# A change to a kernel

A Trainium2 kernel in raw Bass. Each change is traced through the code before it is run; then its result is given, and at the end why.

## The inputs

From the reference program:

~~~python
kernel_name = 'mk_seq_postln_d2_jaxref_r8_e1a34d'
~~~

The reference program's inputs, by name, type and shape:

~~~text
L0_attn_x: float32 [2, 512, 256]
L0_attn_Wq: float32 [256, 256]
L0_attn_Wk: float32 [256, 256]
L0_attn_Wv: float32 [256, 256]
L0_attn_Wo: float32 [256, 256]
L0_ffn_SU_ug: float32 [256]
L0_ffn_SU_dp: float32 [1024]
L0_ffn_Wscale_ug: float32 [2048]
L0_ffn_Wscale_dp: float32 [256]
L0_ffn_W_up: float32 [1024, 256]
L0_ffn_W_gate: float32 [1024, 256]
L0_ffn_W_down: float32 [256, 1024]
L1_attn_w_qkv: float32 [3072, 256]
L1_attn_w_out: float32 [256, 2048]
L1_attn_q_norm_w: float32 [64]
L1_attn_k_norm_w: float32 [64]
L1_ffn_w_gate: float32 [1024, 256]
L1_ffn_w_up: float32 [1024, 256]
L1_ffn_w_down: float32 [256, 1024]
~~~

## The kernel

This version passes the check below. Parts that the changes do not touch are left out, as marked.

~~~python
from contextlib import ExitStack
import numpy as np
import concourse.bass as bass
from concourse import mybir
ALU = mybir.AluOpType
ACT = mybir.ActivationFunctionType
AX = mybir.AxisListType
F32 = mybir.dt.float32
F32R = mybir.dt.float32r
BF16 = mybir.dt.bfloat16
P = 128
B, T, C = 2, 512, 256
KB = C // P
TT = T // P
LN_EPS = 1e-5
H0, HD0 = 16, 16
HG = 4
NHG = H0 // HG
ATTN_THRESHOLD, ATTN_EPS = -0.1, 1e-6
W0_AT = [0, 512, 896, 1152]
W0_COLS = 1280
INTER = 1024
NI = INTER // P
KV, REP, HD1 = 8, 4, 64
WIN = 64
NQ = T // WIN
GW = (REP + 1) * HD1
GV = GW + HD1
RMS_EPS = 1e-6
MASKED = -1e30
NIT = B * KV
SLOTS = 3
FLAG = 2
RING = 6
CHUNKS = ([("x", 0, "split", "dve"), ("w0", 0, "split", "dve"), ("sel", 0, "copy", "dve"),
# ... lines 36 to 38 left out
          + [("msk", 0, "copy", "dve"), ("eye", 0, "copy", "dve")]
          + [("qkv", g, "split", "pool") for g in range(KV)]
          + [("wout", i, "split", "pool") for i in range(NIT)]
          + [("ug1", c, "split", "pool") for c in range(4)]
          + [("down1", c, "split", "pool") for c in range(2)])
LOADS = [k for k, ch in enumerate(CHUNKS) if ch[2] != "tree"]
CHUNK_NO = {(name, c): k for k, (name, c, _, _) in enumerate(CHUNKS)}
CHUNK_COLS = {"x": 1024, "w0": 1024, "sel": 1024, "had": P, "down0": 1024, "ug0": 1024, "msk": 1024, "eye": P,
              "qkv": KB * GV, "wout": 512, "ug1": 1024, "down1": 1024}
def counted(k, wanted):
    return sum(1 for ch in CHUNKS[:k + 1] if wanted(ch))
def has(i):
    return 0 <= i < NIT
def program_steps():
# ... lines 53 to 91 left out
    for k in range(NIT + 5):
# ... lines 93 to 95 left out
        if k == KV + 5:
            s.append(("xt", 3, 0))
        if k >= 5 and (k - 5) % KV == KV - 1:
            s.append(("ln", 2, (k - 5) // KV))
        if k == NIT + 3:
# ... lines 101 to 111 left out
STEPS = program_steps()
def post_ln_two_layers(nc, dram, out):
    with ExitStack() as ctx:
        def sem(name):
            return ctx.enter_context(nc.semaphore(name))
        def place(scope, name, shape, dt):
            return scope.enter_context(nc.sbuf_tensor(name, [P] + shape, dt))
        def keep(name, shape, dt=F32):
            return place(ctx, name, shape, dt)
# ... lines 121 to 140 left out
        bias0 = keep("bias_threshold", [1])
        half = keep("minus_half", [REP * (REP + 1)])
        stats = keep("ln_stats", [TT, 6])
        mv = keep("ln_mean_var", [TT, 2])
# ... lines 145 to 157 left out
        with ExitStack() as s:
# ... lines 159 to 162 left out
            sq = place(s, "squares", [TT, GW], F32)
            qhl = place(s, "q_rows_high_low", [TT, REP, 2, HD1], F32R)
            khl = place(s, "k_rows_high_low", [TT, 2, 2, HD1], F32R)
            wol = place(s, "wout_low", [2, 2, C], F32R)
            end_b = nc.sbuf_base
# ... lines 168 to 183 left out
        base_c = nc.sbuf_base
        with ExitStack() as s:
            w0h = place(s, "w0_high", [2, KB, 512], F32R)
            w0l = place(s, "w0_low", [2, KB, 512], F32R)
            qkh = place(s, "qk0_high", [2, KB, T], F32R)
            qkl = place(s, "qk0_low", [2, KB, T], F32R)
            stk = place(s, "qk0_stacks", [2, 2, 2, T], F32R)
            vaug = place(s, "v0_and_ones", [TT, H0, 32], F32)
            osb = place(s, "out0_t", [T], F32)
            an = place(s, "out0_rows", [TT, C], F32)
            prep_at = (nc.sbuf_base - base_c) // 4
            ath = place(s, "out0_t_high", [KB, T], F32R)
            atl = place(s, "out0_t_low", [KB, T], F32R)
        with ExitStack() as s:
            place(s, "below_prep", [prep_at], F32)
            ph = place(s, "prep_high", [1024], F32R)
            pl = place(s, "prep_low", [1024], F32R)
        with ExitStack() as s:
            place(s, "below_ffn", [4096], F32)
            sg = place(s, "silu_gate", [2, T], F32)
            hf = place(s, "hidden", [2, T], F32)
            hh = place(s, "hidden_high", [3, T], F32R)
            hl = place(s, "hidden_low", [3, T], F32R)
        with ExitStack() as s:
            qst = place(s, "q_stack", [2, NQ, P], F32R)
            kst = place(s, "k_stack", [2, 2, T], F32R)
            v1 = place(s, "v1_rows", [5, 2, TT, HD1], F32)
            pr = place(s, "probs", [4, 4, P], F32)
            prt = place(s, "probs_t", [4, 512], F32)
            ah = place(s, "out1_t_high", [2, T], F32R)
            al = place(s, "out1_t_low", [2, T], F32R)
            woh = place(s, "wout_high", [2, 2, C], F32R)
            cos5 = place(s, "cos_weighted", [TT, GW], F32)
            sin5 = place(s, "sin_weighted", [TT, GW], F32)
            ctab = place(s, "cos_sin_table", [2, TT, HD1], F32)
            nw = place(s, "norm_weights", [2, GW], F32)
            ssq = place(s, "square_sums", [TT * (REP + 1)], F32)
            rr = place(s, "rms_inverse", [TT * (REP + 1)], F32)
            negm = place(s, "minus_max", [4, 4], F32)
            mx = place(s, "row_max", [4, 4], F32)
            psum1 = place(s, "prob_sums", [4, 4], F32)
            pinv = place(s, "prob_inverse", [4, 4], F32)
        ps = ctx.enter_context(nc.psum_tensor("psum", [P, 8, 512], F32))
        full = [sem(f"bank{i}_full") for i in range(8)]
        emptied_ = [sem(f"bank{i}_emptied") for i in range(8)]
        ch_in = [sem(f"chunk_in{i}") for i in range(SLOTS)]
        ch_hi = sem("chunk_high")
        ch_lo = {"dve": sem("chunk_low_dve"), "pool": sem("chunk_low_pool")}
        const_in = {name: sem("in_" + name) for name in
                    ("identity", "causal", "sign_ug", "sign_dp", "scale_ug", "scale_dp")}
        identr_set = sem("identity_r_set")
        scales_set = sem("scales_set")
        pair_done = sem("ug0_pair_done")
        rows_in = [sem(f"x_rows_in{b}") for b in range(B)]
        tree_in = sem("tree_in")
        tables_in = sem("tables_in")
        stored = sem("rows_stored")
        bias_set = sem("bias_set")
        vaug_zero = sem("v0_zeroed")
        vaug_set = sem("v0_ones_set")
        half_set = sem("minus_half_set")
        vlink = sem("dve_own_order")
        plink = sem("pool_own_order")
        ln_var = sem("ln_var_ready")
        ln_rstd = sem("ln_rstd_ready")
        xn_done = sem("x_rows_ready")
        hi_done = sem("high_of_bank")
        w_mask = sem("weights0_masked")
        tree_done = sem("tree_done")
        dn_hi = sem("down0_high_done")
        dn_lo = sem("down0_low_done")
        hh_done, hl_done = sem("hidden_high_done"), sem("hidden_low_done")
        tabs_done = sem("rope_tables_done")
        sq_done, ss_done, rr_done = sem("squares_done"), sem("square_sums_done"), sem("rms_inverse_done")
        sin_done, cos_done, rope_sum = sem("sin_part_done"), sem("cos_part_done"), sem("rope_sum_done")
        qn_done = sem("roped_done")
        rows_hi, rows_lo = sem("qk_rows_high"), sem("qk_rows_low")
        v1_done = sem("v1_done")
# ... lines 262 to 265 left out
        def chunk_wait(eng, key):
            k = CHUNK_NO[key]
            kind, low = CHUNKS[k][2:]
            if kind != "copy":
                eng.wait_ge(ch_hi, counted(k, lambda c: c[2] != "copy"))
            eng.wait_ge(ch_lo[low], counted(k, lambda c: c[3] == low))
        def emptied(eng, *keys):
            for key in keys:
                bank, n = job[key]
                eng.wait_ge(emptied_[bank], n + 1)
# ... lines 276 to 278 left out
        def _(pe):
            def claim(key, bank=None):
                if bank is None:
                    bank = ring_at[0] % RING
                    ring_at[0] += 1
                job[key] = (bank, fills[bank])
                if fills[bank]:
                    pe.wait_ge(emptied_[bank], fills[bank])
                fills[bank] += 1
                return ps[:, bank, :], full[bank]
            def three(o, a, b_, first, last, **kw):
                (ah_, al_), (bh_, bl_) = a, b_
                nc.tensor.matmul(o, ah_, bh_, start=first, stop=False, **kw)
                nc.tensor.matmul(o, ah_, bl_, start=False, stop=False, **kw)
                return nc.tensor.matmul(o, al_, bh_, start=False, stop=last, **kw)
            def x_ready(layer, b):
                if layer == 0:
                    chunk_wait(pe, ("x", b))
                else:
                    emptied(pe, *[("xt", layer, b, kb) for kb in range(KB)])
            def qk0(b):
                x_ready(0, b)
                chunk_wait(pe, ("w0", 0))
                for z in range(2):
                    for m in range(KB):
                        o, done = claim(("qk0", b, z, m))
                        for kb in range(KB):
                            at = z * C + m * P
                            mm = three(o, (w0h[:, 0, kb, at:at + P], w0l[:, 0, kb, at:at + P]),
                                       (xh[:, b, kb, :], xl[:, b, kb, :]), kb == 0, kb == KB - 1)
                        mm.then_inc(done, 1)
            def v0(b):
                chunk_wait(pe, ("w0", 1))
                for half_ in range(2):
                    o, done = claim(("v0", b, half_))
                    for t2 in range(2):
                        t = 2 * half_ + t2
                        for kb in range(KB):
                            mm = three(o[:, t2 * C:(t2 + 1) * C],
                                       (xh[:, b, kb, t * P:(t + 1) * P], xl[:, b, kb, t * P:(t + 1) * P]),
                                       (w0h[:, 1, kb, 0:C], w0l[:, 1, kb, 0:C]), kb == 0, kb == KB - 1)
                    mm.then_inc(done, 1)
# ... lines 321 to 357 left out
            def turn0(b, hg):
                emptied(pe, ("pv0", b, hg))
                pe.wait_ge(const_in["identity"], 16)
                o, done = claim(("turn0", b, hg), 7)
                for t in range(TT):
                    mm = nc.tensor.transpose(o[:, t * P:(t + 1) * P], osb[:, t * P:(t + 1) * P], ident[:])
                mm.then_inc(done, 1)
            def at0(b):
                emptied(pe, *[("turn0", b, hg) for hg in range(NHG)])
                for kb in range(KB):
                    o, done = claim(("at0", b, kb))
                    for t in range(TT):
                        mm = nc.tensor.transpose(o[:, t * P:(t + 1) * P], an[:, t, kb * P:(kb + 1) * P], ident[:])
                    mm.then_inc(done, 1)
# ... lines 372 to 382 left out
            def xt(layer, b):
                pe.wait_ge(xn_done, (layer - 1) * B + b + 1)
                for kb in range(KB):
                    o, done = claim(("xt", layer, b, kb))
                    for t in range(TT):
                        mm = nc.tensor.transpose(o[:, t * P:(t + 1) * P], xn[:, b * TT + t, kb * P:(kb + 1) * P],
                                                 ident[:])
                    mm.then_inc(done, 1)
            def prep_ug(c):
                chunk_wait(pe, ("ug0", c))
                for m in range(KB):
                    o, done = claim(("prep_ug", c, m))
                    nc.tensor.matmul(o, had[:], ph[:, m * 512:(m + 1) * 512], start=True, stop=False)
                    nc.tensor.matmul(o, had[:], pl[:, m * 512:(m + 1) * 512], start=False, stop=True).then_inc(done, 1)
            def prep_down(c):
                chunk_wait(pe, ("had", 0))
                chunk_wait(pe, ("down0", c))
                for m in range(2):
                    o, done = claim(("prep_down", c, m))
                    nc.tensor.matmul(o, had[:], ph[:, m * 512:(m + 1) * 512], start=True, stop=False)
                    nc.tensor.matmul(o, had[:], pl[:, m * 512:(m + 1) * 512], start=False,
                                     stop=True).then_inc(done, 1)
            acc = {}
            def ffn(layer, n):
# ... lines 407 to 422 left out
                if n >= FLAG:
# ... lines 424 to 433 left out
                    for t in range(TT):
                        o, done = acc[t // 2]
                        at = (i % 4) * C
                        mm = three(o[:, (t % 2) * C:(t % 2) * C + C],
                                   (hh[:, n % 3, t * P:(t + 1) * P], hl[:, n % 3, t * P:(t + 1) * P]),
                                   (dh[:, i // 4, at:at + C], dl[:, i // 4, at:at + C]),
                                   i == 0 and t % 2 == 0, i == NI - 1, skip_group_check=True)
                        if i == NI - 1 and t % 2:
                            mm.then_inc(done, 1)
            def proj1(k, t):
                b, g = divmod(k, KV)
                if t == 0:
                    if g == 0:
                        x_ready(2, b)
                    chunk_wait(pe, ("qkv", g))
                o, done = claim(("proj1", k, t))
                for kb in range(KB):
                    mm = three(o[:, 0:GV], (xh[:, b, kb, t * P:(t + 1) * P], xl[:, b, kb, t * P:(t + 1) * P]),
                               (qkvh[:, g, kb * GV:(kb + 1) * GV], qkvl[:, g, kb * GV:(kb + 1) * GV]),
                               kb == 0, kb == KB - 1)
                mm.then_inc(done, 1)
            def turned(o, rows):
                return nc.tensor.matmul(o, rows.rearrange("p a d -> p (a d)"), identr[:], start=True, stop=True)
            def turn1k(k, t2):
                if k == 0:
                    pe.wait_ge(identr_set, 1)
                pe.wait_ge(rows_hi, k + 1)
                pe.wait_ge(rows_lo, k + 1)
                o, done = claim(("turn1k", k, t2))
                for z in range(2):
                    for t in range(2):
                        mm = turned(o[:, z * 256 + t * P:z * 256 + (t + 1) * P], khl[:, 2 * t2 + t, z, :, :])
                mm.then_inc(done, 1)
            def turn1q(k, t):
                o, done = claim(("turn1q", k, t))
                for h in range(REP):
                    mm = turned(o[:, h * P:(h + 1) * P], qhl[:, t, h, :, :])
                mm.then_inc(done, 1)
            def scores1(k, c):
                chunk_wait(pe, ("eye", 0))
                o, done = claim(("scores1", k, c))
                emptied(pe, ("turn1q", k, c))
                if c == 0:
                    emptied(pe, ("turn1k", k, 0), ("turn1k", k, 1))
                nc.tensor.matmul(o, eye2[0:64, :], wmask[0:64, 0 if c == 0 else 1, :], start=True, stop=False,
                                 skip_group_check=True)
                for q2 in range(2):
                    qb = 2 * c + q2
                    k0 = max(0, (qb - 1) * WIN)
                    k1 = (qb + 1) * WIN
                    for hp in range(2):
                        at = (2 * q2 + hp) * P + P - (k1 - k0)
                        for z in range(2):
                            mm = nc.tensor.matmul(o[:, at:at + k1 - k0], qst[:, hp, qb, :], kst[:, k % 2, z, k0:k1],
                                                  start=False, stop=z == 1, skip_group_check=True)
                mm.then_inc(done, 1)
            def turn_p(k, c):
                pe.wait_ge(pr_done, 4 * k + c + 1)
                o, done = claim(("turn1p", k, c))
                for q in range(4):
                    mm = nc.tensor.transpose(o[:, q * P:(q + 1) * P], pr[:, c, q, :], ident[:])
                mm.then_inc(done, 1)
            def pv1(k, half_):
                pe.wait_ge(v1_done, k + 1)
                o, done = claim(("pv1", k, half_))
                emptied(pe, ("turn1p", k, 2 * half_), ("turn1p", k, 2 * half_ + 1))
                for c2 in range(2):
                    pv = prt[:, 2 * half_ + c2, :].rearrange("p (qb hp h w) -> p qb hp h w", qb=2, hp=2, h=2)
                    for q2 in range(2):
                        for h2 in range(2):
                            at = (2 * c2 + q2) * P
                            mm = nc.tensor.matmul(o[64 * h2:64 * h2 + 64, at:at + P],
                                                  v1[:, k % 5, 1 - q2, 2 * half_ + c2, :],
                                                  pv[:, q2, :, h2, :], start=True, stop=True)
                mm.then_inc(done, 1)
            acc1 = {}
            def out1(k, half_):
                b, g = divmod(k, KV)
                if g == 0:
                    acc1[half_] = claim(("y", 2, b, half_), 6 + half_)
                chunk_wait(pe, ("wout", k))
                emptied(pe, ("pv1", k, half_))
                o, done = acc1[half_]
                for t2 in range(2):
                    t = 2 * half_ + t2
                    for hp in range(2):
                        mm = three(o[:, t2 * C:(t2 + 1) * C],
                                   (ah[:, hp, t * P:(t + 1) * P], al[:, hp, t * P:(t + 1) * P]),
                                   (woh[:, k % 2, hp, :], wol[:, k % 2, hp, :]),
                                   g == 0 and hp == 0 and t2 == 0, g == KV - 1 and hp == 1,
                                   skip_group_check=True)
                if g == KV - 1:
                    mm.then_inc(done, 1)
            def attn1(k):
                for j in range(4):
                    if has(k - 4):
                        scores1(k - 4, j)
                    if j and has(k - 3):
                        if j == 1:
                            turn1k(k - 3, 0)
                            turn1k(k - 3, 1)
                        for t in ((0,), (1, 2), (3,))[j - 1]:
                            turn1q(k - 3, t)
                    if j < 2 and has(k - 5):
                        turn_p(k - 5, j + 2)
                    if j >= 2 and has(k - 4):
                        turn_p(k - 4, j - 2)
                    if has(k - 5):
                        (pv1, out1)[j % 2](k - 5, j // 2)
                    if has(k):
                        proj1(k, j)
            do = dict(qk0=qk0, v0=v0, stack0=stack0, scores0=scores0, pv0=pv0, turn0=turn0, at0=at0, wo0=wo0, xt=xt,
                      prep_ug=prep_ug, prep_down=prep_down, ffn=ffn, attn1=attn1)
            for step, *args in STEPS:
                if step in do:
                    do[step](*args)
        def take(eng, key):
            bank, n = job[key]
            eng.wait_ge(full[bank], n + 1)
            return ps[:, bank, :], emptied_[bank]
        def filled(eng, key):
            bank, n = job[key]
            eng.wait_ge(full[bank], n + 1)
        def raw_chunk(eng, k):
            n = LOADS.index(k)
            eng.wait_ge(ch_in[n % SLOTS], 16 * (n // SLOTS + 1))
            return raw[:, n % SLOTS, 0:CHUNK_COLS[CHUNKS[k][0]]]
        def chunk_target(name, c):
            if name == "x":
                return [a[:, c].rearrange("p k t -> p (k t)") for a in (xh, xl)]
            if name == "w0":
                return [a[:, c].rearrange("p k t -> p (k t)") for a in (w0h, w0l)]
            if name in ("ug0", "down0"):
                return [ph[:], pl[:]]
            if name == "wout":
                return [a[:, c % 2].rearrange("p k t -> p (k t)") for a in (woh, wol)]
            return [a[:, c, :] for a in {"qkv": (qkvh, qkvl), "ug1": (ug1h, ug1l), "down1": (dn1h, dn1l)}[name]]
        def to_qst(o, t):
            dst = qst[:, :, 2 * t:2 * t + 2, :].rearrange("p hp q (h w) -> p hp h q w", h=2)
            return dst, o.rearrange("p (hp h q w) -> p hp h q w", hp=2, h=2, q=2)
        @block.sync
        def _(sp):
            def load_chunk(n):
                k = LOADS[n]
                name, c = CHUNKS[k][:2]
                if n >= SLOTS:
                    chunk_wait(sp, CHUNKS[LOADS[n - SLOTS]][:2])
                sp.dma_start(raw[:, n % SLOTS, 0:CHUNK_COLS[name]],
                             dram[name][:, c % KV if name == "wout" else c, :]).then_inc(ch_in[n % SLOTS], 16)
            def load_const(tile, name):
                sp.dma_start(tile[:], dram[name]).then_inc(const_in[name], 16)
# ... lines 585 to 595 left out
            for n in range(SLOTS + 2, len(LOADS)):
                if CHUNKS[LOADS[n]][0] == "msk":
                    chunk_wait(sp, ("ug0", 3))
                    sp.dma_start(xn[:, TT:, :], dram["x_rows"][:, TT:, :]).then_inc(rows_in[1], 16)
                    filled(sp, ("y", 0, B - 1, 1))
                    sp.dma_start(ctab[:], dram["cos_sin"]).then_inc(tables_in, 16)
                    sp.dma_start(nw[:], dram["norm_w"]).then_inc(tables_in, 16)
# ... lines 603 to 608 left out
        def _(act):
            def high(key, dst, **scale):
                o, _ = take(act, key)
                hi_no[key] = len(hi_no) + 1
                if scale:
                    nc.scalar.activation(dst, o, ACT.Copy, **scale).then_inc(hi_done, 1)
                else:
                    nc.scalar.copy(dst, o).then_inc(hi_done, 1)
# ... lines 617 to 630 left out
            def qk0(b):
                for z in range(2):
                    for m in range(KB):
                        high(("qk0", b, z, m), qkh[:, z, m, :])
            def v0(b):
                act.wait_ge(vaug_zero, 1)
                for half_ in range(2):
                    o, done = take(act, ("v0", b, half_))
                    nc.scalar.copy(vaug[:, 2 * half_:2 * half_ + 2, :, 0:HD0],
                                   o.rearrange("p (t h d) -> p t h d", t=2, h=H0)).then_inc(done, 1)
            def stack0(b, hg):
                for j2 in range(2):
                    o, done = take(act, ("stack0", b, hg, 0, j2))
                    nc.scalar.copy(stk[:, hg % 2, 0, j2, :], o).then_inc(done, 1)
            def scores0(b, hg):
                act.wait_ge(bias_set, 1)
                for part in range(3):
                    at, w = [(0, 512), (512, 384), (896, 384)][part]
                    for h4 in (0, 2):
                        o, done = take(act, ("scores0", b, hg, part, h4))
                        nc.scalar.activation(wt[:, hg % 2, h4, at:at + w], o[:, 0:w], ACT.Relu,
                                             bias=bias0[:]).then_inc(done, 1)
            def pv0(b, hg):
                o, done = take(act, ("pv0", b, hg))
                n = b * NHG + hg
                if n:
                    filled(act, ("turn0",) + divmod(n - 1, NHG))
                nc.scalar.copy(osb[:], o).then_inc(done, 1)
            def at0(b):
                for kb in range(KB):
                    high(("at0", b, kb), ath[:, kb, :])
            def xt(layer, b):
                for kb in range(KB):
                    high(("xt", layer, b, kb), xh[:, b, kb, :])
            def prep_ug(c):
                act.wait_ge(const_in["sign_ug"], 16)
                for m in range(KB):
                    high(("prep_ug", c, m), ug0h[:, c, m * 512:(m + 1) * 512], scale=sign_ug[:, m:m + 1])
            def prep_down(c):
                for m in range(2):
                    emptied(act, ("prep_down", c, m))
                    nc.scalar.copy(dn0h[:, c, m * 512:(m + 1) * 512], dtmp[:]).then_inc(dn_hi, 1)
# ... lines 673 to 685 left out
            def proj1(k, t):
                o, done = take(act, ("proj1", k, t))
                nc.scalar.copy(qraw[:, k % 2, t, :], o[:, 0:GV]).then_inc(done, 1)
            def squares(k):
                for t in range(TT):
                    emptied(act, ("proj1", k, t))
                if k:
                    act.wait_ge(ss_done, k)
                nc.scalar.activation(sq[:], qraw[:, k % 2, :, 0:GW], ACT.Square).then_inc(sq_done, 1)
            def turn1k(k, t2):
                o, done = take(act, ("turn1k", k, t2))
                nc.scalar.copy(kst[:, k % 2, :, t2 * 256:(t2 + 1) * 256],
                               o.rearrange("p (z t) -> p z t", z=2)).then_inc(done, 1)
            def turn1q(k, t):
                o, done = take(act, ("turn1q", k, t))
                nc.scalar.copy(*to_qst(o, t)).then_inc(done, 1)
            def exps(k, c):
                o, done = take(act, ("scores1", k, c))
                act.wait_ge(mx_done, 4 * k + c + 1)
                for q in range(4):
                    e = nc.scalar.activation(pr[:, c, q, :], o[:, q * P:(q + 1) * P], ACT.Exp,
                                             bias=negm[:, c, q:q + 1], scale=float(HD1) ** -0.5,
                                             accum_out=psum1[:, c, q:q + 1])
                e.then_inc(done, 1)
            def rows_high(k):
                act.wait_ge(qn_done, k + 1)
                nc.scalar.copy(qhl[:, :, :, 0, :], qn[:, :, 0:REP * HD1].rearrange("p t (h d) -> p t h d", h=REP))
                nc.scalar.copy(khl[:, :, 0, :, :],
                               qn[:, :, REP * HD1:GW].rearrange("p t (a d) -> p t a d", a=1).to_broadcast(
                                   [P, TT, 2, HD1])).then_inc(rows_hi, 1)
            def turn_p(k, c):
                o, done = take(act, ("turn1p", k, c))
                nc.scalar.copy(prt[:, c, :], o).then_inc(done, 1)
            def pv1(k, half_):
                o, _ = take(act, ("pv1", k, half_))
                hi_no[("pv1", k, half_)] = len(hi_no) + 1
                nc.scalar.copy(ah[:, :, half_ * 256:(half_ + 1) * 256].rearrange("p hp (q w) -> p q hp w", q=4),
                               o.rearrange("p (q hp w) -> p q hp w", q=4, hp=2)).then_inc(hi_done, 1)
            def attn1(k):
                for j in range(4):
                    if j == 0 and has(k - 1):
                        squares(k - 1)
                    if j == 1 and has(k - 3):
                        turn1k(k - 3, 0)
                    if has(k - 4):
                        exps(k - 4, j)
                    if j in (1, 2) and has(k - 3):
                        turn1q(k - 3, (0, 2)[j - 1])
                    if j == 0 and has(k - 5):
                        turn_p(k - 5, 2)
                    if j == 2 and has(k - 4):
                        turn_p(k - 4, 0)
                    if j % 2 == 0 and has(k - 5):
                        pv1(k - 5, j // 2)
                    if j == 3 and has(k - 4):
                        chunk(("wout", k - 4))
                    if has(k):
                        if j == 0 and k >= 2:
                            act.wait_ge(cos_done, k - 1)
                            act.wait_ge(sin_done, k - 1)
                            act.wait_ge(v1_done, k - 1)
                        proj1(k, j)
                    if j == 3 and has(k - 2):
                        if k >= 3:
                            filled(act, ("turn1q", k - 3, 3))
                        rows_high(k - 2)
            do = dict(chunk=chunk, qk0=qk0, v0=v0, stack0=stack0, scores0=scores0, pv0=pv0, at0=at0, xt=xt,
                      prep_ug=prep_ug, prep_down=prep_down, ffn=ffn, attn1=attn1)
            for step, *args in STEPS:
                if step in do:
                    do[step](*args)
        @block.vector
        def _(dve):
            links = [0]
            def link(ins):
                links[0] += 1
                ins.then_inc(vlink, 1)
                dve.wait_ge(vlink, links[0])
            def low(key, dst, hi, o=None):
                o_, done = take(dve, key)
                dve.wait_ge(hi_done, hi_no[key])
                nc.vector.tensor_tensor(dst, o_ if o is None else o(o_), hi.bitcast(F32), ALU.subtract).then_inc(
                    done, 1)
            def chunk(key):
                k = CHUNK_NO[key]
                name, c, kind, lo = CHUNKS[k]
                if lo != "dve":
                    return
                if kind == "tree":
                    dve.wait_ge(tree_done, 1)
                    r = tree[:, 1, 4 * c:4 * c + 4, :].rearrange("p a b -> p (a b)")
                else:
                    r = raw_chunk(dve, k)
                if kind == "pair":
                    if c:
                        dve.wait_ge(ch_hi, counted(k - 1, lambda x: x[2] != "copy"))
                    else:
                        dve.wait_ge(dn_lo, 4)
                    nc.vector.tensor_tensor(pair[:, 0:512], r[:, 0:512], r[:, 512:1024], ALU.add)
                    nc.vector.tensor_tensor(pair[:, 512:1024], r[:, 0:512], r[:, 512:1024], ALU.subtract).then_inc(
                        pair_done, 1)
                    dve.wait_ge(pair_done, c + 1)
                    r = pair[:]
# ... lines 789 to 801 left out
            def qk0(b):
                for z in range(2):
                    for m in range(KB):
                        low(("qk0", b, z, m), qkl[:, z, m, :], qkh[:, z, m, :])
            def stack0(b, hg):
                for j2 in range(2):
                    o, done = take(dve, ("stack0", b, hg, 1, j2))
                    nc.vector.tensor_copy(stk[:, hg % 2, 1, j2, :], o).then_inc(done, 1)
            def scores0(b, hg):
                for part in range(3):
                    at, w = [(0, 512), (512, 384), (896, 384)][part]
                    for h4 in (1, 3):
                        o, done = take(dve, ("scores0", b, hg, part, h4))
                        nc.vector.tensor_scalar(wt[:, hg % 2, h4, at:at + w], o[:, 0:w], -ATTN_THRESHOLD, 0.0,
                                                ALU.add, ALU.max).then_inc(done, 1)
            def turn0(b, hg):
                o, done = take(dve, ("turn0", b, hg))
                ov = o.rearrange("p (t h w) -> p t h w", t=TT, h=HG)
                link(nc.vector.tensor_scalar(rs0[:], ov[:, :, :, HD0], ATTN_EPS, None, ALU.add))
                link(nc.vector.reciprocal(ri0[:], rs0[:]))
                nc.vector.tensor_tensor(
                    an[:, :, 64 * hg:64 * hg + 64].rearrange("p t (h d) -> p t h d", h=HG), ov[:, :, :, 0:HD0],
                    ri0[:].rearrange("p t (h a) -> p t h a", a=1).to_broadcast([P, TT, HG, HD0]),
                    ALU.mult).then_inc(done, 1)
            def at0(b):
                for kb in range(KB):
                    low(("at0", b, kb), atl[:, kb, :], ath[:, kb, :])
            def xt(layer, b):
                for kb in range(KB):
                    low(("xt", layer, b, kb), xl[:, b, kb, :], xh[:, b, kb, :])
            def ln(layer, b):
                if layer == 0:
                    dve.wait_ge(rows_in[b], 16)
                for half_ in range(2):
                    o, done = take(dve, ("y", layer, b, half_))
                    at = b * TT + 2 * half_
                    nc.vector.tensor_tensor(xn[:, at:at + 2, :], o.rearrange("p (t c) -> p t c", t=2),
                                            xn[:, at:at + 2, :], ALU.add).then_inc(done, 1)
                    emptied(dve, ("y", layer, b, half_))
                    nc.vector.bn_stats(stats[:, 2 * half_, :], xn[:, at, :])
                    link(nc.vector.bn_stats(stats[:, 2 * half_ + 1, :], xn[:, at + 1, :]))
                    for t in (2 * half_, 2 * half_ + 1):
                        last = nc.vector.bn_aggr(mv[:, t, :], stats[:, t, :])
# ... lines 845 to 847 left out
                for t in range(TT):
                    at = b * TT + t
                    last = nc.vector.tensor_scalar(xn[:, at, :], xn[:, at, :], mv[:, t, 0:1], rstd[:, t:t + 1],
                                                   ALU.subtract, ALU.mult)
                last.then_inc(xn_done, 1)
            def prep_ug(c):
                dve.wait_ge(const_in["sign_ug"], 16)
                for m in range(KB):
                    key = ("prep_ug", c, m)
                    o, done = take(dve, key)
                    dve.wait_ge(hi_done, hi_no[key])
                    cols = slice(m * 512, (m + 1) * 512)
                    nc.vector.scalar_tensor_tensor(out=ug0l[:, c, cols], in0=o, scalar=sign_ug[:, m:m + 1],
                                                   in1=ug0h[:, c, cols].bitcast(F32), op0=ALU.mult,
                                                   op1=ALU.subtract).then_inc(done, 1)
            def prep_down(c):
                dve.wait_ge(const_in["sign_dp"], 16)
                dve.wait_ge(scales_set, 1)
                for m in range(2):
# ... lines 867 to 869 left out
                    for j in range(2):
                        i = 4 * c + 2 * m + j
                        last = nc.vector.scalar_tensor_tensor(
                            out=dtmp[:, j * C:(j + 1) * C], in0=o[:, j * C:(j + 1) * C], scalar=sign_dp[:, i:i + 1],
                            in1=scale_dp[:], op0=ALU.mult, op1=ALU.mult)
                    last.then_inc(done, 1)
            def ffn(layer, n):
                if n >= B * NI:
                    return
                i, nn = n % NI, layer * B * NI + n
                o, done = take(dve, ("ffn", layer, n, 0))
                emptied(dve, ("ffn", layer, n, 1))
                sc = scale_ug[:, i:i + 1] if layer == 0 else 1.0
                nc.vector.scalar_tensor_tensor(out=hf[:, n % 2, :], in0=o, scalar=sc, in1=sg[:, n % 2, :],
                                               op0=ALU.mult, op1=ALU.mult).then_inc(done, 1)
                dve.wait_ge(hh_done, nn + 1)
                nc.vector.tensor_tensor(hl[:, n % 3, :], hf[:, n % 2, :], hh[:, n % 3, :].bitcast(F32),
                                        ALU.subtract).then_inc(hl_done, 1)
            def rope_tables():
                dve.wait_ge(tables_in, 32)
                for z, tab in enumerate((cos5, sin5)):
                    for t in range(TT):
                        last = nc.vector.tensor_tensor(
                            tab[:, t, :].rearrange("p (h d) -> p h d", h=REP + 1),
                            nw[:, z, :].rearrange("p (h d) -> p h d", h=REP + 1),
                            ctab[:, z, t, :].rearrange("p (a d) -> p a d", a=1).to_broadcast([P, REP + 1, HD1]),
                            ALU.mult)
                last.then_inc(tabs_done, 1)
            def values1(k):
                slot, r = k % 5, qraw[:, k % 2]
                for t in range(TT):
                    emptied(dve, ("proj1", k, t))
                if k < 5:
                    nc.vector.memset(v1[0:HD1, slot, 1, 0, :], 0.0)
                nc.vector.tensor_copy(v1[:, slot, 0, :, :], r[:, :, GW:GV])
                nc.vector.tensor_copy(v1[0:64, slot, 1, 1:TT, :], r[64:128, 0:TT - 1, GW:GV])
                nc.vector.tensor_copy(v1[64:128, slot, 1, :, :], r[0:64, :, GW:GV]).then_inc(v1_done, 1)
            def cosines(k):
                if k:
                    dve.wait_ge(qn_done, k)
                for t in range(TT):
                    emptied(dve, ("proj1", k, t))
                if k == 0:
                    dve.wait_ge(tabs_done, 1)
                nc.vector.tensor_tensor(rot1[:], qraw[:, k % 2, :, 0:GW], cos5[:], ALU.mult).then_inc(cos_done, 1)
            def square_sums(k):
                dve.wait_ge(sq_done, k + 1)
                if k:
                    dve.wait_ge(rr_done, k)
                nc.vector.tensor_reduce(ssq[:].rearrange("p (t h) -> p t h", t=TT),
                                        sq[:].rearrange("p t (h d) -> p t h d", d=HD1), AX.X, ALU.add).then_inc(
                                            ss_done, 1)
            def normed(k):
                dve.wait_ge(rope_sum, k + 1)
                dve.wait_ge(rr_done, k + 1)
                if k:
                    dve.wait_ge(rows_lo, k)
                nc.vector.tensor_tensor(
                    qn[:].rearrange("p t (h d) -> p t h d", d=HD1), rot1[:].rearrange("p t (h d) -> p t h d", d=HD1),
                    rr[:].rearrange("p (t h a) -> p t h a", t=TT, a=1).to_broadcast([P, TT, REP + 1, HD1]),
                    ALU.mult).then_inc(qn_done, 1)
            def turn1k(k, t2):
                o, done = take(dve, ("turn1k", k, t2))
                nc.vector.tensor_copy(kst[:, k % 2, :, t2 * 256:(t2 + 1) * 256],
                                      o.rearrange("p (z t) -> p z t", z=2)).then_inc(done, 1)
            def turn1q(k, t):
                o, done = take(dve, ("turn1q", k, t))
                nc.vector.tensor_copy(*to_qst(o, t)).then_inc(done, 1)
            def probs(k, c):
                emptied(dve, ("scores1", k, c))
                link(nc.vector.reciprocal(pinv[:, c, :], psum1[:, c, :]))
                nc.vector.tensor_tensor(pr[:, c], pr[:, c],
                                        pinv[:, c, :].rearrange("p (q a) -> p q a", a=1).to_broadcast([P, 4, P]),
                                        ALU.mult).then_inc(pr_done, 1)
            def maxima(k, c):
                o, done = take(dve, ("scores1", k, c))
                link(nc.vector.tensor_reduce(mx[:, c, :], o.rearrange("p (q w) -> p q w", q=4), AX.X, ALU.max))
                nc.vector.tensor_scalar(negm[:, c, :], mx[:, c, :], -float(HD1) ** -0.5, None,
                                        ALU.mult).then_inc(mx_done, 1)
            def turn_p(k, c):
                o, done = take(dve, ("turn1p", k, c))
                nc.vector.tensor_copy(prt[:, c, :], o).then_inc(done, 1)
            def pv1(k, half_):
                cols = slice(half_ * 256, (half_ + 1) * 256)
                low(("pv1", k, half_), al[:, :, cols].rearrange("p hp (q w) -> p q hp w", q=4),
                    ah[:, :, cols].rearrange("p hp (q w) -> p q hp w", q=4),
                    lambda o: o.rearrange("p (q hp w) -> p q hp w", q=4, hp=2))
            def attn1(k):
                for j in range(4):
                    if has(k - 4):
                        maxima(k - 4, j)
                    if j == 0 and has(k - 5):
                        probs(k - 5, 3)
                    if j and has(k - 4):
                        probs(k - 4, j - 1)
                    if j == 1 and has(k - 3):
                        turn1k(k - 3, 1)
                    if j in (2, 3) and has(k - 3):
                        turn1q(k - 3, (1, 3)[j - 2])
                    if j == 1 and has(k - 5):
                        turn_p(k - 5, 3)
                    if j == 3 and has(k - 4):
                        turn_p(k - 4, 1)
                    if j % 2 == 0 and has(k - 5):
                        pv1(k - 5, j // 2)
                    if j == 0 and has(k - 1):
                        square_sums(k - 1)
                    if j == 1 and has(k - 2):
                        normed(k - 2)
                    if j == 2 and has(k - 1):
                        cosines(k - 1)
                    if j == 3 and has(k - 1):
                        values1(k - 1)
            do = dict(chunk=chunk, qk0=qk0, stack0=stack0, scores0=scores0, turn0=turn0, at0=at0, xt=xt, ln=ln,
                      prep_ug=prep_ug, prep_down=prep_down, ffn=ffn, rope_tables=rope_tables, attn1=attn1)
            nc.vector.memset(bias0[:], -ATTN_THRESHOLD).then_inc(bias_set, 1)
            nc.vector.memset(vaug[:], 0.0).then_inc(vaug_zero, 1)
            dve.wait_ge(vaug_zero, 1)
            nc.vector.memset(vaug[:, :, :, HD0:HD0 + 1], 1.0).then_inc(vaug_set, 1)
            def tree_step():
                for name in ("identity", "scale_ug", "scale_dp"):
                    dve.wait_ge(const_in[name], 16)
                nc.vector.tensor_copy(identr[:], ident[:]).then_inc(identr_set, 1)
                nc.vector.tensor_scalar(scale_ug[:], scale_ug[:], float(C) ** -0.5, None, ALU.mult)
                nc.vector.tensor_scalar(scale_dp[:], scale_dp[:], float(INTER) ** -0.5, None,
                                        ALU.mult).then_inc(scales_set, 1)
            do["tree"] = tree_step
            for step, *args in STEPS:
                if step in do:
                    do[step](*args)
        @block.gpsimd
        def _(pool):
            links = [0]
            def link(ins):
                links[0] += 1
                ins.then_inc(plink, 1)
                pool.wait_ge(plink, links[0])
            def tree_step():
                pool.wait_ge(tree_in, 16)
                for n, st in enumerate((4, 2, 1)):
                    a = tree[:, n % 2].rearrange("p (g z s) c -> p g z (s c)", z=2, s=st)
                    o = tree[:, 1 - n % 2].rearrange("p (g z s) c -> p g z (s c)", z=2, s=st)
                    nc.gpsimd.tensor_tensor(o[:, :, 0, :], a[:, :, 0, :], a[:, :, 1, :], ALU.add)
                    last = nc.gpsimd.tensor_tensor(o[:, :, 1, :], a[:, :, 0, :], a[:, :, 1, :], ALU.subtract)
                    if st > 1:
                        link(last)
                last.then_inc(tree_done, 1)
            def chunk(key):
                k = CHUNK_NO[key]
                name, c, kind, lo = CHUNKS[k]
                if lo != "pool":
                    return
                hi, dst = chunk_target(name, c)
                r = raw_chunk(pool, k)
                pool.wait_ge(ch_hi, counted(k, lambda x: x[2] != "copy"))
                nc.gpsimd.tensor_tensor(dst, r, hi.bitcast(F32), ALU.subtract).then_inc(ch_lo["pool"], 1)
            def scores0(b, hg):
                if b + hg == 0:
                    pool.wait_ge(const_in["causal"], 16)
                for kb in range(TT):
                    if kb < 3:
                        emptied(pool, *[("scores0", b, hg, kb, h4) for h4 in range(HG)])
                    w = wt[:, hg % 2, :, W0_AT[kb]:W0_AT[kb] + P]
                    nc.gpsimd.tensor_tensor(
                        w, w, tri[:].rearrange("p (a q) -> p a q", a=1).to_broadcast([P, HG, P]),
                        ALU.mult).then_inc(w_mask, 1)
            def prep_down(c):
                for m in range(2):
                    cols = slice(m * 512, (m + 1) * 512)
                    pool.wait_ge(dn_hi, 2 * c + m + 1)
                    nc.gpsimd.tensor_tensor(dn0l[:, c, cols], dtmp[:], dn0h[:, c, cols].bitcast(F32),
                                            ALU.subtract).then_inc(dn_lo, 1)
            def ln(layer, b):
                pool.wait_ge(ln_var, layer * B + b + 1)
                link(nc.gpsimd.tensor_scalar(var_eps[:], mv[:, :, 1], LN_EPS, None, ALU.add))
                nc.gpsimd.tensor_tensor(rstd[:], var_eps[:], half[:, 0:TT], ALU.pow).then_inc(ln_rstd, 1)
            def rows_low(k):
                pool.wait_ge(rows_hi, k + 1)
                nc.gpsimd.tensor_tensor(qhl[:, :, :, 1, :],
                                        qn[:, :, 0:REP * HD1].rearrange("p t (h d) -> p t h d", h=REP),
                                        qhl[:, :, :, 0, :].bitcast(F32), ALU.subtract)
                nc.gpsimd.tensor_tensor(khl[:, :, 1, :, :],
                                        qn[:, :, REP * HD1:GW].rearrange("p t (a d) -> p t a d", a=1).to_broadcast(
                                            [P, TT, 2, HD1]),
                                        khl[:, :, 0, :, :].bitcast(F32), ALU.subtract).then_inc(rows_lo, 1)
            def sines(k):
                for t in range(TT):
                    emptied(pool, ("proj1", k, t))
                if k:
                    pool.wait_ge(rope_sum, k)
                else:
                    pool.wait_ge(tabs_done, 1)
                rv = qraw[:, k % 2, :, 0:GW].rearrange("p t (h z d) -> p t h z d", h=REP + 1, z=2)
                sv = sin5[:].rearrange("p t (h z d) -> p t h z d", h=REP + 1, z=2)
                ov = rot2[:].rearrange("p t (h z d) -> p t h z d", h=REP + 1, z=2)
                for z in range(2):
                    last = nc.gpsimd.tensor_tensor(ov[:, :, :, z, :], rv[:, :, :, 1 - z, :], sv[:, :, :, z, :], ALU.mult)
                last.then_inc(sin_done, 1)
            def rms_inverses(k):
                pool.wait_ge(ss_done, k + 1)
                if k:
                    pool.wait_ge(qn_done, k)
                link(nc.gpsimd.tensor_scalar(rr[:], ssq[:], 1.0 / HD1, RMS_EPS, ALU.mult, ALU.add))
                nc.gpsimd.tensor_tensor(rr[:], rr[:], half[:], ALU.pow).then_inc(rr_done, 1)
            def rope_sums(k):
                pool.wait_ge(cos_done, k + 1)
                pool.wait_ge(sin_done, k + 1)
                nc.gpsimd.tensor_tensor(rot1[:], rot1[:], rot2[:], ALU.add).then_inc(rope_sum, 1)
            def attn1(k):
                if has(k - 3):
                    rows_low(k - 3)
                if has(k - 1):
                    sines(k - 1)
                    rms_inverses(k - 1)
                    rope_sums(k - 1)
                if has(k - 4):
                    chunk(("wout", k - 4))
            do = dict(tree=tree_step, chunk=chunk, scores0=scores0, prep_down=prep_down, ln=ln, attn1=attn1)
            nc.gpsimd.memset(half[:], -0.5).then_inc(half_set, 1)
            pool.wait_ge(half_set, 1)
            for step, *args in STEPS:
                if step in do:
                    do[step](*args)
def constants():
    f = np.float32
    p = np.arange(P)
    had = np.array([[(-1.0) ** bin(i & j).count("1") for j in range(P)] for i in range(P)], f)
    sel = np.zeros((P, 2, 4, 2, P), f)
    for j in range(4):
        for par in range(2):
            for copy in range(4):
                for i in range(HD0):
                    row, col = HD0 * (2 * j + par) + i, 64 * par + HD0 * copy + i
                    sel[row, 0, j, copy % 2, col] = 1.0
                    sel[row, 1, j, copy // 2, col] = float(HD0) ** -0.5
    q, j = np.arange(WIN)[:, None], np.arange(P)[None, :]
    near = (j > q) & (j <= q + WIN)
    plain = np.where(near, 0.0, MASKED).astype(f)
    first = np.where(near & (j >= WIN), 0.0, MASKED).astype(f)
    msk = np.zeros((P, 1, 1024), f)
    msk[:WIN, 0] = np.concatenate([first, first] + [plain] * 6, axis=1)
    eye = np.zeros((P, 1, P), f)
    eye[:WIN, 0] = np.concatenate([np.eye(WIN, dtype=f)] * 2, axis=1)
    inv = (f(1.0) / f(10000.0) ** (np.arange(0, HD1, 2, dtype=f) / f(HD1))).astype(f)
    ang = np.arange(T, dtype=f)[:, None] * inv[None, :]
    emb = np.concatenate([ang, ang], axis=-1)
    sign = np.where(np.arange(HD1) < HD1 // 2, f(-1.0), f(1.0))
    tab = np.stack([np.cos(emb), np.sin(emb) * sign])
    return {
# ... lines 1119 to 1123 left out
        "eye": eye,
        "cos_sin": np.ascontiguousarray(tab.reshape(2, TT, P, HD1).transpose(2, 0, 1, 3)).astype(f),
    }
def kernel(L0_attn_x, L0_attn_Wq, L0_attn_Wk, L0_attn_Wv, L0_attn_Wo, L0_ffn_SU_ug, L0_ffn_SU_dp, L0_ffn_Wscale_ug,
# ... lines 1128 to 1132 left out
    def k_rows(w):
        w = a(w).T
        return w.reshape(w.shape[0] // P, P, w.shape[1]).transpose(1, 0, 2)
    def up_gate(up, gate):
        w = np.stack([k_rows(up), k_rows(gate)], axis=2)
        w = w.reshape(P, KB, 2, 4, 2, P).transpose(0, 3, 1, 4, 2, 5)
        return w.reshape(P, 4, 1024)
    nq, nk = KV * REP * HD1, KV * HD1
    qkv = k_rows(L1_attn_w_qkv)
    qkv = np.concatenate([qkv[:, :, :nq].reshape(P, KB, KV, REP * HD1),
                          qkv[:, :, nq:nq + nk].reshape(P, KB, KV, HD1),
                          qkv[:, :, nq + nk:].reshape(P, KB, KV, HD1)], axis=3)
    w0 = np.stack([np.concatenate([k_rows(L0_attn_Wq), k_rows(L0_attn_Wk)], axis=2),
                   np.concatenate([k_rows(L0_attn_Wv), k_rows(L0_attn_Wo)], axis=2)], axis=1)
    qw, kw = a(L1_attn_q_norm_w), a(L1_attn_k_norm_w)
    qr, kr = np.roll(qw, HD1 // 2), np.roll(kw, HD1 // 2)
    norm_w = np.stack([np.concatenate([qw] * REP + [kw]), np.concatenate([qr] * REP + [kr])])
    x = a(L0_attn_x)
    arrays = dict(constants())
# ... lines 1152 to 1169 left out
    for name, v in arrays.items():
        v = np.ascontiguousarray(v)
        feed["in_" + name] = v
        dram[name] = nc.dram_tensor("in_" + name, v.shape, mybir.dt.from_np(v.dtype), kind="ExternalInput").ap()
    out = nc.dram_tensor("out", (B, T, C), F32, kind="ExternalOutput").ap()
# ... lines 1175 to 1178 left out
~~~

## The check

Each version is built for the chip and then run in the instruction-level simulator with its race detector on. The run must end, and the outputs must be finite and agree with the reference within bounds. A version can fail by a data race, a semaphore race, a deadlock, NaN or inf, wrong values, a read of memory that it has not written, or a refusal by the build. The simulator fills memory that was never written with NaN and refuses most reads of bytes that still belong to an earlier tile. The race detector takes semaphore waits and drains, with what follows from them, as order. Queue order serves between TensorE's matmuls and transposes, except in the row-tile case below; on another engine it does not order a compute instruction's write after an earlier compute instruction's read, whatever the distance. It also counts as data races, when nothing orders them, two engines on one PSUM bank and 32-partition quadrant, reads included; two matmuls from different row tiles of one tiling mode into one bank and quadrant; and two Pool instructions in which different Q7 cores both read or both write the same 16 partitions, the cores being counted from each operand's start partition. A wait on an engine's compute instruction covers its earlier compute instructions. Most reads of SBUF or PSUM bytes last written under another tensor's name are refused, padding included.

## Change 1, to the kernel above

~~~diff
--- before.py
+++ after.py
@@ -218,7 +218,7 @@
             ctab = place(s, "cos_sin_table", [2, TT, HD1], F32)
             nw = place(s, "norm_weights", [2, GW], F32)
             ssq = place(s, "square_sums", [TT * (REP + 1)], F32)
-            rr = place(s, "rms_inverse", [TT * (REP + 1)], F32)
+            rr = place(s, "rms_inverse", [2, TT * (REP + 1)], F32)
             negm = place(s, "minus_max", [4, 4], F32)
             mx = place(s, "row_max", [4, 4], F32)
             psum1 = place(s, "prob_sums", [4, 4], F32)
@@ -528,11 +528,11 @@
                 for j in range(4):
                     if has(k - 4):
                         scores1(k - 4, j)
+                    if j == 1 and has(k - 3):
+                        turn1k(k - 3, 0)
+                        turn1k(k - 3, 1)
                     if j and has(k - 3):
-                        if j == 1:
-                            turn1k(k - 3, 0)
-                            turn1k(k - 3, 1)
-                        for t in ((0,), (1, 2), (3,))[j - 1]:
+                        for t in ((0, 1), (2,), (3,))[j - 1]:
                             turn1q(k - 3, t)
                     if j < 2 and has(k - 5):
                         turn_p(k - 5, j + 2)
@@ -727,10 +727,14 @@
                         squares(k - 1)
                     if j == 1 and has(k - 3):
                         turn1k(k - 3, 0)
+                    if j == 3 and has(k - 2):
+                        if k >= 3:
+                            filled(act, ("turn1q", k - 3, 3))
+                        rows_high(k - 2)
                     if has(k - 4):
                         exps(k - 4, j)
                     if j in (1, 2) and has(k - 3):
-                        turn1q(k - 3, (0, 2)[j - 1])
+                        turn1q(k - 3, 2 * j - 2)
                     if j == 0 and has(k - 5):
                         turn_p(k - 5, 2)
                     if j == 2 and has(k - 4):
@@ -745,10 +749,6 @@
                             act.wait_ge(sin_done, k - 1)
                             act.wait_ge(v1_done, k - 1)
                         proj1(k, j)
-                    if j == 3 and has(k - 2):
-                        if k >= 3:
-                            filled(act, ("turn1q", k - 3, 3))
-                        rows_high(k - 2)
             do = dict(chunk=chunk, qk0=qk0, v0=v0, stack0=stack0, scores0=scores0, pv0=pv0, at0=at0, xt=xt,
                       prep_ug=prep_ug, prep_down=prep_down, ffn=ffn, attn1=attn1)
             for step, *args in STEPS:
@@ -926,7 +926,7 @@
                     dve.wait_ge(rows_lo, k)
                 nc.vector.tensor_tensor(
                     qn[:].rearrange("p t (h d) -> p t h d", d=HD1), rot1[:].rearrange("p t (h d) -> p t h d", d=HD1),
-                    rr[:].rearrange("p (t h a) -> p t h a", t=TT, a=1).to_broadcast([P, TT, REP + 1, HD1]),
+                    rr[:, k % 2, :].rearrange("p (t h a) -> p t h a", t=TT, a=1).to_broadcast([P, TT, REP + 1, HD1]),
                     ALU.mult).then_inc(qn_done, 1)
             def turn1k(k, t2):
                 o, done = take(dve, ("turn1k", k, t2))
@@ -964,8 +964,8 @@
                         probs(k - 4, j - 1)
                     if j == 1 and has(k - 3):
                         turn1k(k - 3, 1)
-                    if j in (2, 3) and has(k - 3):
-                        turn1q(k - 3, (1, 3)[j - 2])
+                    if j in (1, 3) and has(k - 3):
+                        turn1q(k - 3, j)
                     if j == 1 and has(k - 5):
                         turn_p(k - 5, 3)
                     if j == 3 and has(k - 4):
@@ -1067,10 +1067,11 @@
                 last.then_inc(sin_done, 1)
             def rms_inverses(k):
                 pool.wait_ge(ss_done, k + 1)
-                if k:
-                    pool.wait_ge(qn_done, k)
-                link(nc.gpsimd.tensor_scalar(rr[:], ssq[:], 1.0 / HD1, RMS_EPS, ALU.mult, ALU.add))
-                nc.gpsimd.tensor_tensor(rr[:], rr[:], half[:], ALU.pow).then_inc(rr_done, 1)
+                if k >= 2:
+                    pool.wait_ge(qn_done, k - 1)
+                r = rr[:, k % 2, :]
+                link(nc.gpsimd.tensor_scalar(r, ssq[:], 1.0 / HD1, RMS_EPS, ALU.mult, ALU.add))
+                nc.gpsimd.tensor_tensor(r, r, half[:], ALU.pow).then_inc(rr_done, 1)
             def rope_sums(k):
                 pool.wait_ge(cos_done, k + 1)
                 pool.wait_ge(sin_done, k + 1)
~~~

### Trace

1. Hunks in order.
 - `rr` goes from `[20]` to `[2, 20]` floats, which shifts `negm`, `mx`, `psum1` and `pinv`.
 - PE: `turn1q(k-3, 1)` moves from j=2 to j=1. The order of `turn1k` is kept.
 - ACT: `rows_high(k-2)` with its `filled` wait goes ahead of `exps(k-4, 3)` at j=3 (hunks 3 and 4). The `turn1q` index `2*j-2` still gives t=0 and t=2.
 - DVE: `normed` reads `rr[:, k % 2, :]`.
 - DVE: `turn1q` t=1 moves to j=1, and t=3 stays at j=3.
 - Pool: `rms_inverses` writes slot `k % 2` and waits `qn_done >= k-1` from k=2, where it waited `qn_done >= k`.

2. Space and overlay. The last scope sums to 8192+8192+10240+8192+8192+4096+4096+4096+5120+5120+2048+2560 = 70144 bytes, then `ssq` 80, `rr` 160 and four small tiles at 64 each: 70560. The layer-0 scope is 8192·4+16384+8192+2048+4096 = 63488, plus `ath` and `atl` at 8192: 71680. The peak of the overlay therefore does not move. The shifted tiles stay within bytes formerly of `pl` and `atl` (67584 to 71680).

3. Are the new bytes written under their name before a read? `rr[:, 0, :]` is written by `rms_inverses(0)` and read by `normed(0)` after `rr_done >= 1`; slot 1 likewise with k=1 and `rr_done >= 2`. `mx`, `negm`, `psum1` and `pinv` are each written for column c before their read. Older readers of `pl` and `atl` are PE matmuls issued before `proj1`, and the pool write waits `ss_done`, which follows `sq_done`, which follows `emptied proj1`, which follows PE. Closed.

4. Shapes. `r` is [P, 20], as are `ssq[:]` and `half[:]` (REP·(REP+1) = 20). In `normed`, "p (t h a)" with t=4, a=1 gives h=5. All operands are in SBUF, legal for Pool.

5. Is slot reuse of `rr` safe with the weaker wait? k=0 writes slot 0 and k=1 writes slot 1, neither with an earlier reader. k=2 writes slot 0 and waits `qn_done >= 1`, which is `normed(0)`, its last reader. k=15 waits `qn_done >= 14`, which is `normed(13)`. Pool's own earlier `pow` on the slot is also covered, since `normed(k-2)` itself waited `rr_done >= k-1`. The `link` orders the first op before `pow`.

6. Did the removed `qn_done >= k` protect anything else on Pool? The next writer is `rope_sums(k)`, overwriting `rot1`, which `normed(k-1)` reads. It waits `cos_done >= k+1`, and `cosines(k)` has `dve.wait_ge(qn_done, k)`. `rot2` is guarded by `rope_sum`. `ssq` is rewritten only after `rr_done >= k`. `rows_low` waits `rows_hi`, behind `qn_done`. Nothing is left uncovered.

7. `qst` has one buffer. Does the early `turn1q(k-3, 1)` overwrite blocks 2 and 3 while `scores1(k-4, 1)` reads them? PE at j=1 issues `scores1(k-4, 1)` first, then `turn1k` twice, then `turn1q` 0 and 1. DVE takes `full` of `turn1q(k-3, 1)`, and a wait on a PE instruction covers earlier ones; the Trainium skill says matmuls complete in program order. t=0, 2 and 3 also follow their scores. `scores1(k-3, c)` waits `emptied turn1q`. Sound.

8. Ring claims of a full trip, numbered: s0 0, tp2 1, pv0 2, pr0 3, s1 4, tk0 5, tk1 6, tq0 7, tq1 8, tp3 9, pr1 10, s2 11, tq2 12, tp0 13, pv1 14, pr2 15, s3 16, tq3 17, tp1 18, pr3 19. Each claim needs the one six earlier emptied: 5 needs old 19 (ACT j=3), 6 needs s0 (ACT j=0), 7 needs tp2 (ACT j=0), 8 needs pv0 (DVE j=0), 9 needs pr0 (ACT j=0), 10 needs s1 (ACT j=1), 11 needs tk0 (ACT j=1), 12 needs tk1 (DVE j=1), 13 needs tq0 (ACT j=1), 14 needs tq1 (DVE j=1), 15 needs tp3 (DVE j=1), 16 needs pr1 (ACT j=1), 17 needs s2 (ACT j=2). In the next trip, 0 needs pv1 (DVE j=2), 2 needs s3 and 3 needs tq3. All are released earlier by a consumer that does not wait on the claimant.

9. Does ACT block for ever at j=3 in `filled(act, ("turn1q", k - 3, 3))`, now ahead of `exps(k-4, 3)`? PE reaches claim 17 using releases up to ACT j=2 and DVE j=1. `turn_p(k-4, 0)` needs `probs(k-4, 0)`, DVE j=1, after `exps(k-4, 0)`. The release of s3 is first needed by claim 2 of the next trip, after tq3. No cycle.

10. `rows_high` also waits `qn_done >= k-1`, from `normed(k-2)` at DVE j=1. That needs `rr_done` and `rope_sum` from Pool's trip k-1, and `rows_lo >= k-2` from `rows_low(k-3)`, which waits ACT's previous trip. DVE before it needs in this trip only PE claims up to 9 and ACT's `squares`, `exps` 0 and `pv1` copy at j=0; from Pool it needs the `rr_done` of trip k-1. No cycle. DVE then needs `exps(k-4, 3)` only for `probs` in the next trip.

11. Short trips. k=3 claims: pr0 0, tk0 1, tk1 2, tq0 3, tq1 4, pr1 5, tq2 6, pr2 7, tq3 8; tq3 needs tk1, DVE j=1. k=4: tq3 is 13 and needs 7, pr1, ACT j=1; s3 at 12 needs 6, tq1, DVE j=1. k=16 and 17 (no proj): tq3 is 14 and needs 8, tp3, DVE j=1. k=2 has no `filled` wait and no older rows. In k=18, `has(16)` is false, so `rows_high` does not run. Steps interleaved by `program_steps` are partly left out, yet whole steps sit between these trips in the same order on all engines.

12. Does the earlier `rows_high(k-2)` hit a live `qhl` or `khl`? `filled` on tq3 covers `turn1k(k-3)` and `turn1q(k-3)`, and those waited `rows_lo`, so Pool's read of the high part is done. `qn` is written again only after `rows_lo`. The exp buffers are untouched: `exps(k-4, 3)` writes `pr[:, 3]` after s3 is full, behind tp3 on PE. ACT `chunk` of wout keeps its place.

13. PSUM sharing: `maxima` reads a scores bank first and `exps` waits `mx_done`; the two `turn1k` banks and the `turn1q` banks have one reader each. The per-bank counts keep one increment per fill.

14. Weighing: no fault found. The riskiest new access is Pool's write of `rr[:, k % 2, :]` before `normed(k-1)` has run, closed by `pool.wait_ge(qn_done, k - 1)` with the slot parity. The riskiest reordering, `rows_high` before `exps`, is closed by the ring count in step 9. The forecast is a pass.

Verdict before the run: it passes the check (chance of passing: 93 in 100).

### Result

The version passed the check.

## Why change 1 passed

A near version failed with a data race:

~~~text
RaceCondition: Single-core race (core 0)
WRITE(q_stack) without proper synchronization with prior op READ(q_stack) which is PE instruction #1148, but this WRITE is only synchronized with PE instructions through #1135.
Prior Instruction I-1718 :  PE Matmult out=[dt.float32@psum_set+512:[[4096, 128], [1, 128]]] in=[dt.float32r@k_stack_set+832:[[2048, 128], [1, 128]], dt.float32r@q_stack_set+768:[[2048, 128], [1, 128]]] start_tensor_calc=False stop_tensor_calc=True tile_size=(128, 128) tile_position=(0, 0) 
[cut]
~~~

From that version to this one:

~~~diff
--- before.py
+++ after.py
@@ -532,7 +532,7 @@
                         turn1k(k - 3, 0)
                         turn1k(k - 3, 1)
-                    if j in (1, 2) and has(k - 3):
-                        turn1q(k - 3, 2 * j - 2)
-                        turn1q(k - 3, 2 * j - 1)
+                    if j and has(k - 3):
+                        for t in ((0, 1), (2,), (3,))[j - 1]:
+                            turn1q(k - 3, t)
                     if j < 2 and has(k - 5):
                         turn_p(k - 5, j + 2)
@@ -728,4 +728,8 @@
                     if j == 1 and has(k - 3):
                         turn1k(k - 3, 0)
+                    if j == 3 and has(k - 2):
+                        if k >= 3:
+                            filled(act, ("turn1q", k - 3, 3))
+                        rows_high(k - 2)
                     if has(k - 4):
                         exps(k - 4, j)
@@ -746,8 +750,4 @@
                             act.wait_ge(v1_done, k - 1)
                         proj1(k, j)
-                    if j == 2 and has(k - 2):
-                        if k >= 3:
-                            filled(act, ("turn1q", k - 3, 3))
-                        rows_high(k - 2)
             do = dict(chunk=chunk, qk0=qk0, v0=v0, stack0=stack0, scores0=scores0, pv0=pv0, at0=at0, xt=xt,
                       prep_ug=prep_ug, prep_down=prep_down, ffn=ffn, attn1=attn1)
@@ -965,6 +965,6 @@
                     if j == 1 and has(k - 3):
                         turn1k(k - 3, 1)
-                    if j in (1, 2) and has(k - 3):
-                        turn1q(k - 3, 2 * j - 1)
+                    if j in (1, 3) and has(k - 3):
+                        turn1q(k - 3, j)
                     if j == 1 and has(k - 5):
                         turn_p(k - 5, 3)
~~~

The easiest place to break is `q_stack`, which has one copy for all rounds. `scores1(k - 4, 3)` reads blocks 6 and 7 of `qst`, and the copy out of `turn1q(k - 3, 3)` overwrites them. In this version PE issues `turn1q` with t=3 at j=3, after `scores1(k - 4, 3)`. The copy's `take` waits for that later PE instruction, and by the stated check a wait on an engine's compute instruction covers its earlier compute instructions.

The near version issued t=2 and t=3 together at j=2 through `2 * j - 1`, before `scores1(k - 4, 3)`, and DVE copied t=3 at j=2 as well. The fill then proved only older PE work. The message agrees: the read is at `q_stack_set+768`, which is 6·128, so hp 0, block 6. `k_stack_set+832` is 512+320, so z=1 with k0=320, a matmul of c=3. The write was ordered only through PE #1135, while the read is #1148. The message does not name the writer; DVE's t=3 copy is likely.

For `rr`, the slot parity with `pool.wait_ge(qn_done, k - 1)` keeps Pool off the slot until `normed(k - 2)` has read it.

On a chip. No chip run of this version is shown, and a pass in the simulator leaves that open.

The trace in hindsight. The forecast was right. Step 7 decided it: it asked whether an early `turn1q` overwrites `qst` under `scores1`, and placed t=3 after its scores, which is the point the near version broke. Steps 5 and 6 closed `rr`, and steps 8 to 11 the ring with the moved `rows_high`; their claim numbers recount correctly.

Step 2 is false in one sum: "four small tiles at 64 each: 70560". The total is 70144+80+160+256 = 70640, still under 71680, so its conclusion stands.

Step 11's "whole steps sit between these trips in the same order" rests on the partly left-out `program_steps`. The pass settles that doubt for the simulator, and that the moved `rows_high` does not deadlock.

To carry over. When a transpose whose result overwrites a single-copy operand is moved earlier in a software pipeline, check for each block that it is still issued after the previous round's last matmul reading that block, since the copy's wait covers only PE work issued up to that transpose.
